# A change to a kernel

A Trainium2 kernel in raw Bass. Each change is traced through the code before it is run; then its result is given, and at the end why.

## The inputs

From the reference program:

~~~python
kernel_name = 'mk_adaln_ffn_d1_seqx_r8_2f0212'
~~~

The reference program's inputs, by name, type and shape:

~~~text
x: float32 [128, 32, 512]
itok_B_78_3631: int32 [128]
L0_cond_log_dt: float32 [32]
L0_cond_C: float32 [32, 64, 2]
L0_cond_log_A_real: float32 [32, 64]
L0_cond_A_imag: float32 [32, 64]
L0_cond_D: float32 [32]
L0_ffn_gate_w: float32 [1376, 512]
L0_ffn_up_w: float32 [1376, 512]
L0_ffn_down_w: float32 [512, 1376]
L0_ffn_gate_w_scale: float32 []
L0_ffn_up_w_scale: float32 []
L0_ffn_down_w_scale: float32 []
L0_ffn_gate_in_scale: float32 []
L0_ffn_up_in_scale: float32 []
L0_ffn_down_in_scale: float32 []
~~~

## The kernel

This version passes the check below. Parts that the changes do not touch are left out, as marked.

~~~python
from contextlib import ExitStack
import math
import numpy as np
import concourse.bass as bass
from concourse import mybir
F32 = mybir.dt.float32
F32R = mybir.dt.float32r
BF16 = mybir.dt.bfloat16
I32 = mybir.dt.int32
ALU = mybir.AluOpType
ACT = mybir.ActivationFunctionType
P = 128
B, C, L = 128, 32, 512
N = 64
I = 1376
HB = 4
NBLK = C // HB
TOK = HB * B
LB = L // P
CH = -(-I // P)
TAIL = I - (CH - 1) * P
PAIRS = (CH + 1) // 2
KA, KB = 16, 32
M = KB + KA
JC = C // 2
FIRST = 2
LEN0, UNIT, STEPS = M + 1, M + 1 + 4, M + 1 + 4 + KA
CONSTS = STEPS + M
PADK = P - 1
ROW = 640
K_GROUPS = [slice(0, FIRST), slice(FIRST, 6), slice(6, JC)]
WARM = (7, 7)
EARLY, MIDDLE = 2 * P, 5 * P
READ = 1
EMPTY = 2
UP20 = 2.0 ** 20
DOWN20 = 2.0 ** -20
FLOOR = 1.5 * 2.0 ** -6
TOP = 448.0 * 2.0 ** -20
MAGIC = 1.5 * 2.0 ** 23
LOG2E = 1.4426950408889634
LN2_HI = 0.693145751953125
LN2_LO = 0.6931471805599453 - LN2_HI
INV_2PI = 1.0 / (2 * math.pi)
TURN = 6.283185
PI2_1 = 6.28125
PI2_2 = 2 * math.pi - PI2_1
PI_IN = 3.1415925
def width(c):
    return P if c < CH - 1 else TAIL
def pair_rows(e):
    return (P, 2) if e < PAIRS - 1 else (TAIL, 1)
def adaln_ffn_kernel(nc, xT, xn, params, scales, wg_d, wu_d, wd_d, out):
    kpad = nc.dram_tensor("kpad_scratch", (C, ROW), F32, kind="Internal")
    toep_d = bass.AP(kpad, 0, [[HB * ROW, NBLK], [1, P], [ROW, HB], [1, L]])
    with ExitStack() as ctx:
        def sb(name, shape, dt=F32):
            return ctx.enter_context(nc.sbuf_tensor(name, shape, dt))
        def sem(name):
            return ctx.enter_context(nc.semaphore(name))
        def bank(name):
            return ctx.enter_context(nc.psum_tensor(name, [P, 512], F32))
# ... lines 63 to 71 left out
        dsk, cst = prm[:, 5 * JC:6 * JC], prm[:, 6 * JC:]
        scl, leni = sl[:, 0:6], sl[:, 6:].bitcast(I32)
        lenf = sb("lenf", [P, B])
        mask = sb("mask", [P, LB, B])
        fac = sb("fac", [P, 10])
        R_GATE, R_UP, S_GATE, S_UP, S_DOWN, R_DOWN, T_UP, D_GATE, D_UP = range(9)
        sm = sb("sm", [P, 40, JC])
        zrow = sb("zrow", [C, P])
        toep = [sb(f"toep{i}", [P, HB, L]) for i in range(2)]
# ... lines 81 to 92 left out
        def inside(tile, lo, *shape):
            flat = tile[:].rearrange("p a b -> p (a b)")
            flat = flat if flat.dtype == F32 else flat.bitcast(F32)
            flat = flat[:, lo:lo + math.prod(shape)]
            if len(shape) == 3:
                return flat.rearrange("p (j t m) -> p j t m", t=shape[1], m=shape[2])
            return flat.rearrange("p (j m) -> p j m", m=shape[1])
        turns, whole = inside(res[0], 0, JC, M), inside(res[0], JC * M, JC, M)
        wave = inside(res[1], 0, JC, 2, M)
        dec = inside(hq[0], 0, JC, M)
# ... lines 103 to 106 left out
        params_in, scales_in = sem("params_in"), sem("scales_in")
# ... lines 108 to 113 left out
        xlast_in = sem("xlast_in")
        chain = sem("chain")
        zeros_set, zeros_in, k_stored = sem("zeros_set"), sem("zeros_in"), [sem(f"k_stored{i}") for i in range(len(K_GROUPS))]
        toep_first = [sem(f"toep_first{h}") for h in range(HB)]
        dec_arg_ready, dec_ready = sem("dec_arg_ready"), sem("dec_ready")
        angle_ready, sines_ready = sem("angle_ready"), sem("sines_ready")
        turns_ready, abs_turns_ready, wave_ready = sem("turns_ready"), sem("abs_turns_ready"), sem("wave_ready")
        g_ready, scales_ready, fac_ready = sem("g_ready"), sem("scales_ready"), sem("fac_ready")
# ... lines 122 to 127 left out
        down_ready, out_done, last_done = sem("down_ready"), sem("out_done"), sem("last_done")
        stored = sem("stored")
        def at_least(eng, s, v):
            if not (isinstance(v, int) and v <= 0):
                eng.wait_ge(s, v)
        def k_in_bank(i, half):
            js = K_GROUPS[i]
            bank, lo = (down_ps, gate_ps, down_ps)[i][half], (0, 0, 2 * KB)[i]
            return bank[0:KA, lo:lo + (js.stop - js.start) * KB].rearrange("p (j b) -> p j b", b=KB)
        def rows_of_k(i, half):
            return krow[:].rearrange("p (j f) b -> p j f b", f=2)[:, K_GROUPS[i], half]
        def last_bank(t, cols):
            return gate_ps[0] if cols.start else (y_ps[0], y_ps[1], down_ps[0], down_ps[1])[t]
        block = ctx.enter_context(nc.Block())
        @block.sync
        def _(sp):
            sp.dma_start(prm[:], params).then_inc(params_in, 16)
            sp.dma_start(sl[:], scales).then_inc(scales_in, 16)
            sp.wait_ge(zeros_set, 1)
            sp.dma_start(bass.AP(kpad, 0, [[ROW, C], [1, PADK]]), zrow[:, 0:PADK]).then_inc(zeros_in, 16)
            def load_x_t(g, par):
                sp.dma_start(xt[par][:], xT[g]).then_inc(xt_in[par], 16)
            def load_toep(g, par):
                sp.dma_start(toep[par][:], toep_d[g]).then_inc(conv_in[par], 16)
            def copy_x(g, par):
                sp.dma_start(out[:, bass.ts(g, HB), :], xn[:, bass.ts(g, HB), :]).then_inc(copied[par], 16)
            load_x_t(0, 0)
            load_x_t(1, 1)
            def store_k(b):
                lo, n = 2 * K_GROUPS[b].start, 2 * (K_GROUPS[b].stop - K_GROUPS[b].start)
                sp.wait_ge(k_copied, 2 * (b + 1))
                sp.dma_start(bass.AP(kpad, lo * ROW + PADK, [[KB, KA], [ROW, n], [1, KB]]),
                             krow[:, lo:lo + n, :]).then_inc(k_stored[b], 16)
            store_k(0)
            sp.wait_ge(zeros_in, 16)
            sp.wait_ge(k_stored[0], 16)
            for h in range(HB):
                sp.dma_start(toep[0][:, h], toep_d[0, :, h]).then_inc(toep_first[h], 16)
            store_k(1)
            sp.wait_ge(k_stored[1], 16)
            load_toep(1, 1)
            store_k(2)
            def next_conv(g, par):
                at_least(sp, y_ready, HB * (g - 1))
                load_x_t(g, par)
                load_toep(g, par)
            sp.wait_ge(y_ready, HB)
            load_x_t(2, 0)
            sp.wait_ge(k_stored[2], 16)
            load_toep(2, 0)
            copy_x(0, 0)
            next_conv(3, 1)
            copy_x(1, 1)
            with sp.Fori(0, (NBLK - 4) // 2) as j:
                for par in range(2):
                    at_least(sp, added[par], 16 * (j + 1))
                    copy_x(2 * j + 2 + par, par)
                    next_conv(2 * j + 4 + par, par)
            sp.wait_ge(added[0], 16 * (NBLK // 2 - 1))
            copy_x(NBLK - 2, 0)
            sp.wait_ge(y_ready, HB * (NBLK - 1))
            sp.dma_start(xt[0][:], xn[:, HB * (NBLK - 1):HB * NBLK, :]).then_inc(xlast_in, 16)
            for t, part, cols in LAST_PARTS:
                sp.wait_ge(last_done, t + part + 1)
                sp.dma_start(out[:, HB * (NBLK - 1) + t, cols], xt[0][:, t, cols]).then_inc(stored, 16)
            sp.wait_ge(stored, 16 * len(LAST_PARTS))
        @block.gpsimd
        def _(pool):
            nc.gpsimd.memset(zrow[:], 0.0).then_inc(zeros_set, 1)
            pool.wait_ge(zeros_in, 16)
            pool.wait_ge(scales_in, 16)
            pool.dma_start(wg[:, :, 0:EARLY], wg_d[:, :, 0:EARLY]).then_inc(gate_in, 16)
            pool.dma_start(wu[:, :, 0:EARLY], wu_d[:, :, 0:EARLY]).then_inc(up_in, 16)
            pool.wait_ge(toep_first[HB - 1], 16)
            pool.dma_start(wg[:, :, EARLY:MIDDLE], wg_d[:, :, EARLY:MIDDLE]).then_inc(middle_in, 16)
            pool.dma_start(wu[:, :, EARLY:MIDDLE], wu_d[:, :, EARLY:MIDDLE]).then_inc(middle_in, 16)
            pool.dma_start(wg[:, :, MIDDLE:], wg_d[:, :, MIDDLE:]).then_inc(weights_in, 16)
            pool.dma_start(wu[:, :, MIDDLE:], wu_d[:, :, MIDDLE:]).then_inc(weights_in, 16)
            pool.wait_ge(conv_in[1], 16)
            pool.dma_start(wd[:, 0:CH - 1, :],
                           wd_d[0:(CH - 1) * P, :].rearrange("(k p) n -> p k n", p=P)).then_inc(down_in, 16)
            pool.dma_start(wd[0:TAIL, CH - 1, :], wd_d[(CH - 1) * P:I, :]).then_inc(down_in, 16)
            def add_to_x(g, par, half):
                at_least(pool, out_done, EMPTY + HB * (g + 1))
                at_least(pool, copied[par], 16 * (half + 1))
                pool.dma_start(out[:, bass.ts(g, HB), :], res[par][:], accum_op=ALU.add).then_inc(added[par], 16)
            add_to_x(0, 0, 0)
            with pool.Fori(0, (NBLK - 4) // 2) as j:
                add_to_x(2 * j + 1, 1, j)
                add_to_x(2 * j + 2, 0, j + 1)
            add_to_x(NBLK - 3, 1, (NBLK - 3) // 2)
            add_to_x(NBLK - 2, 0, (NBLK - 2) // 2)
            pool.wait_ge(added[0], 16 * (NBLK // 2))
            pool.wait_ge(added[1], 16 * (NBLK // 2 - 1))
        @block.scalar
        def _(act):
            act.wait_ge(dec_arg_ready, 1)
            nc.scalar.activation(dec, dec, ACT.Exp).then_inc(dec_ready, 1)
            act.wait_ge(angle_ready, 1)
            nc.scalar.activation(sm[:, 12, :], sm[:, 11, :], ACT.Sin)
            nc.scalar.activation(sm[:, 13, :], sm[:, 11, :], ACT.Sin, scale=0.5).then_inc(sines_ready, 1)
            act.wait_ge(params_in, 16)
            def waves(i):
                js = K_GROUPS[i]
                act.wait_ge(turns_ready, i + 1)
                nc.scalar.activation(whole[:, js], turns[:, js], ACT.Abs).then_inc(abs_turns_ready, 1)
                nc.scalar.activation(wave[:, js, 1], turns[:, js], ACT.Sin, scale=-TURN)
                act.wait_ge(abs_turns_ready, i + 1)
                nc.scalar.activation(wave[:, js, 0], whole[:, js], ACT.Sin, bias=cst[:, M:M + 1],
                                     scale=-TURN).then_inc(wave_ready, 1)
            def copy_k(i):
                for half in range(2):
                    act.wait_ge(k_ready, 2 * i + half + 1)
                    nc.scalar.copy(rows_of_k(i, half), k_in_bank(i, half)).then_inc(k_copied, 1)
            waves(0)
            copy_k(0)
            waves(1)
            copy_k(1)
            waves(2)
            act.wait_ge(fac_ready, 1)
            nc.scalar.activation(sil[0][:, 0:1], fac[:, 0:1], ACT.Silu)
            def scale_y(g, h):
                m = HB * g + h
                q = h % 2
                at_least(act, ym_done, m + 1)
                at_least(act, yt_done, m - 1)
                nc.scalar.activation(yv[q][:, 0, :], ym[q][:], ACT.Copy, scale=fac[:, D_GATE:D_GATE + 1])
                nc.scalar.activation(yv[q][:, 1, :], ym[q][:], ACT.Copy, scale=fac[:, D_UP:D_UP + 1])
            def magnitude_y(g, h):
                m = HB * g + h
                q = h % 2
                at_least(act, yr_done, m - 1)
                nc.scalar.activation(yc[q][:, 0, :], ym[q][:], ACT.Abs, scale=fac[:, R_GATE:R_GATE + 1])
                nc.scalar.activation(yc[q][:, 1, :], ym[q][:], ACT.Abs,
                                     scale=fac[:, R_UP:R_UP + 1]).then_inc(yscaled, 1)
            def abs_prod(m, e, n):
                w, k = pair_rows(e)
                at_least(act, prod_done, n)
                at_least(act, hr_done, m - 1)
                nc.scalar.activation(hc[e % 2][0:w, 0:k], hv[e % 2][0:w, 0:k], ACT.Abs, scale=UP20).then_inc(abs_ready, 1)
            def down_scaled(g, par, half, t):
                if t == 0:
                    at_least(act, copied[par], 16 * (half + 1))
                at_least(act, down_ready, READ + HB * g + t + 1)
                nc.scalar.activation(res[par][:, t, :], down_ps[t % 2][:], ACT.Copy,
                                     scale=fac[:, S_DOWN:S_DOWN + 1]).then_inc(out_done, 1)
            def slots(g, par, half, first, ahead):
                for c in range(CH):
                    n = CH * g + c
# ... lines 277 to 311 left out
        def _(pe):
            pe.wait_ge(params_in, 16)
            def k_of(i):
                js = K_GROUPS[i]
                pe.wait_ge(g_ready, i + 1)
                for j in range(js.start, js.stop):
                    for t in range(2):
# ... lines 319 to 325 left out
            def warm(count):
                for n in range(count):
                    nc.tensor.matmul(y_ps[n % 2][:], wg[:, 0, 0:P], wg[:, 0:2, 0:EARLY], start=True, stop=True)
            pe.wait_ge(angle_ready, 1)
            for n in range(WARM[0]):
                nc.tensor.matmul(y_ps[n % 2][:, 0:6 * JC + CONSTS], prm[:, 0:P], prm[:], start=True, stop=True)
            k_of(0)
            pe.wait_ge(gate_in, 16)
            warm(WARM[1])
            k_of(1)
            def conv(g, par, half, h, distances):
                m = HB * g + h
                if distances[0] == 0:
                    if isinstance(m, int) and m < HB:
                        pe.wait_ge(toep_first[h], 16)
                    elif h == 0:
                        at_least(pe, conv_in[par], 16 * (half + par))
                    if h == 0:
                        at_least(pe, xt_in[par], 16 * (half + 1))
                    at_least(pe, ym_done, m - 1)
                for d in distances:
                    last = nc.tensor.matmul(y_ps[h % 2][:, d * P:L], toep[par][:, h, d * P:(d + 1) * P],
                                            xt[par][:, h, 0:L - d * P], start=(d == 0), stop=(d == 2))
                if d == 2:
                    last.then_inc(y_ready, 1)
            def down_part(g, par, c):
                for s in range(HB * c, HB * (c + 1)):
# ... lines 353 to 360 left out
                    if k == CH - 1:
                        mm.then_inc(down_ready, 1)
            def by_channel(h):
                pe.wait_ge(yq_ready, h + 1)
                cols = slice(h * B, (h + 1) * B)
                for c in range(2):
                    for ps, wt, version, ready in ((gate_ps, wg, 0, gate_ready), (up_ps, wu, 1, up_ready)):
                        for k in range(LB):
                            mm = nc.tensor.matmul(ps[c][:, cols], wt[:, k, c * P:(c + 1) * P],
                                                  yq[0][:, version, k, cols], start=(k == 0), stop=(k == LB - 1))
                        if h == HB - 1:
                            mm.then_inc(ready, 1)
            def slots(g, par, half, down, ahead):
                for c in range(CH):
                    n = CH * g + c
# ... lines 376 to 419 left out
            for t, chunks, cols in ((0, range(6), full), (1, range(6), full), (0, range(6, 8), full), (1, range(6, 8), full),
# ... lines 421 to 423 left out
                for k in chunks:
                    w = width(k)
                    if t == 0:
                        pe.wait_ge(hq_ready, PAIRS * (NBLK - 1) + k // 2 + 1)
                    if t >= 2 and k == 0:
                        pe.wait_ge(out_done, EMPTY + HB * (NBLK - 1) + t - 3)
                    mm = nc.tensor.matmul(last_bank(t, cols)[:, cols], hq[1][0:w, k, t * P:(t + 1) * P],
                                          wd[0:w, k, cols], start=(k == 0), stop=(k == CH - 1))
                    if k == CH - 1:
                        mm.then_inc(down_ready, 1)
        @block.vector
        def _(dve):
            v = nc.vector
            done = [0]
            def did(ins):
                done[0] += 1
                ins.then_inc(chain, 1)
                return done[0]
            def after(tag):
                dve.wait_ge(chain, tag)
            def link(ins):
                after(did(ins))
            def s(i, n=1):
                return sm[:, i:i + n, :]
            def exp_parts(x, kf, r, q, two_k):
                link(v.tensor_scalar(x, x, -87.0, 88.0, ALU.max, ALU.min))
                link(v.tensor_scalar(kf, x, LOG2E, MAGIC, ALU.mult, ALU.add))
                link(v.tensor_scalar(kf, kf, MAGIC, None, ALU.subtract))
                link(v.scalar_tensor_tensor(r, kf, -LN2_HI, x, ALU.mult, ALU.add))
                link(v.scalar_tensor_tensor(r, kf, -LN2_LO, r, ALU.mult, ALU.add))
                link(v.tensor_scalar(q, r, 1.0 / math.factorial(7), None, ALU.mult))
                two = did(v.tensor_scalar(two_k.bitcast(I32), kf, 127.0, 2.0 ** 23, ALU.add, ALU.mult))
                for d in range(6, 0, -1):
                    last = did(v.scalar_tensor_tensor(q, q, 1.0 / math.factorial(d), r, ALU.add, ALU.mult))
                    after(last)
            v.memset(fac[:], 0.0).then_inc(out_done, EMPTY)
            dve.wait_ge(params_in, 16)
            pr = prm[:, 0:5 * JC].rearrange("p (f h) -> p f h", f=5)
            ai, cr, ci = (pr[:, i:i + 1, :] for i in (2, 3, 4))
            exp_parts(pr[:, 0:2, :], s(0, 2), s(2, 2), s(4, 2), s(6, 2))
            link(v.scalar_tensor_tensor(s(8, 2), s(4, 2), 1.0, s(6, 2), ALU.add, ALU.mult))
            dt, ar = s(8), s(9)
            decay, theta = s(14), s(15)
            x_done = did(v.scalar_tensor_tensor(decay, ar, -1.0, dt, ALU.mult, ALU.mult))
            theta_done = did(v.tensor_tensor(theta, ai, dt, ALU.mult))
            after(theta_done)
            theta_done = did(v.tensor_scalar(s(16), theta, float(KB), None, ALU.mult))
            def by_j(ap, js, m):
                return ap[:, :, js].rearrange("p o j -> p j o").broadcast_to([P, js.stop - js.start, m])
            def multipliers(js):
                return cst[:, 0:M].rearrange("p (o m) -> p o m", o=1).broadcast_to([P, js.stop - js.start, M])
            def in_steps(ap):
                return ap.rearrange("p j (t m) -> p j t m", m=KA)
            def tau_by_j(js):
                return tau[:, :, js].rearrange("p t (j o) -> p j t o", o=1).broadcast_to([P, js.stop - js.start, 3, KA])
            def steps(js):
                table = cst[:, STEPS:CONSTS].rearrange("p (o t m) -> p o t m", o=1, m=KA)
                return table.broadcast_to([P, js.stop - js.start, 3, KA])
            every = slice(0, JC)
            after(x_done)
            v.tensor_tensor(dec, by_j(decay, every, M), multipliers(every), ALU.mult).then_inc(dec_arg_ready, 1)
            thetas, kt, r, tau = s(15, 2), s(2, 2), s(10, 2), s(4, 3)
            x, kx, rx, qx, two_x, less = s(19), s(20), s(21), s(22), s(23), s(17)
            expm1, expx = s(24), s(25)
            norm, half, gre, gim = s(32), s(33), s(34), s(36)
            after(theta_done)
            a = did(v.tensor_scalar(kt, thetas, INV_2PI, MAGIC, ALU.mult, ALU.add))
            b = did(v.tensor_scalar(x, decay, -87.0, None, ALU.max))
            after(a)
            a = did(v.tensor_scalar(kt, kt, MAGIC, None, ALU.subtract))
            after(b)
            b = did(v.tensor_scalar(kx, x, LOG2E, MAGIC, ALU.mult, ALU.add))
            after(a)
            a = did(v.scalar_tensor_tensor(r, kt, -PI2_1, thetas, ALU.mult, ALU.add))
            after(b)
            b = did(v.tensor_scalar(kx, kx, MAGIC, None, ALU.subtract))
            after(a)
            a = did(v.scalar_tensor_tensor(r, kt, -PI2_2, r, ALU.mult, ALU.add))
            after(b)
            b = did(v.scalar_tensor_tensor(rx, kx, -LN2_HI, x, ALU.mult, ALU.add))
            after(a)
            v.tensor_scalar(s(4), s(10), INV_2PI, None, ALU.mult)
            a = did(v.tensor_scalar(s(5, 2), r, INV_2PI, None, ALU.mult))
            after(b)
            b = did(v.scalar_tensor_tensor(rx, kx, -LN2_LO, rx, ALU.mult, ALU.add))
            after(a)
            js = K_GROUPS[0]
            a = did(v.tensor_tensor(in_steps(turns[:, js]), tau_by_j(js), steps(js), ALU.mult))
            v.tensor_scalar(s(11), s(10), PI_IN, -PI_IN, ALU.min, ALU.max).then_inc(angle_ready, 1)
            after(b)
            b = did(v.tensor_scalar(qx, rx, 1.0 / math.factorial(7), None, ALU.mult))
            after(a)
# ... lines 516 to 518 left out
            after(a)
            v.tensor_tensor(turns[:, js], turns[:, js], whole[:, js], ALU.subtract).then_inc(turns_ready, 1)
            after(b)
            b = did(v.scalar_tensor_tensor(qx, qx, 1.0 / math.factorial(5), rx, ALU.add, ALU.mult))
            two = did(v.tensor_scalar(two_x.bitcast(I32), kx, 127.0, 2.0 ** 23, ALU.add, ALU.mult))
            after(b)
            b = did(v.scalar_tensor_tensor(qx, qx, 1.0 / math.factorial(4), rx, ALU.add, ALU.mult))
            c = did(v.scalar_tensor_tensor(norm, ar, 0.5, ar, ALU.mult, ALU.mult))
            after(b)
            b = did(v.scalar_tensor_tensor(qx, qx, 1.0 / math.factorial(3), rx, ALU.add, ALU.mult))
            c = did(v.scalar_tensor_tensor(half, ai, 0.5, ai, ALU.mult, ALU.mult))
            after(b)
            b = did(v.scalar_tensor_tensor(qx, qx, 1.0 / math.factorial(2), rx, ALU.add, ALU.mult))
            after(c)
            c = did(v.tensor_tensor(norm, norm, half, ALU.add))
            p1 = did(v.tensor_tensor(gre, ci, ai, ALU.mult))
            after(b)
            b = did(v.scalar_tensor_tensor(qx, qx, 1.0, rx, ALU.add, ALU.mult))
            after(c)
            c = did(v.reciprocal(norm, norm))
            p2 = did(v.tensor_tensor(s(35), cr, ar, ALU.mult))
            after(b)
            b = did(v.tensor_tensor(qx, qx, two_x, ALU.mult))
            q1 = did(v.tensor_tensor(gim, cr, ai, ALU.mult))
            one = did(v.tensor_scalar(less, two_x, -1.0, None, ALU.add))
            q2 = did(v.tensor_tensor(s(37), ci, ar, ALU.mult))
            after(one)
            b = did(v.tensor_tensor(expm1, qx, less, ALU.add))
            p1 = did(v.tensor_tensor(gre, gre, s(35), ALU.subtract))
            after(q2)
            q1 = did(v.tensor_tensor(gim, gim, s(37), ALU.add))
            after(b)
            b = did(v.tensor_scalar(expx, expm1, 1.0, None, ALU.add))
            after(q1)
            p1 = did(v.tensor_tensor(gre, gre, norm, ALU.mult))
            q1 = did(v.tensor_tensor(gim, gim, norm, ALU.mult))
            dve.wait_ge(sines_ready, 1)
            sr, si = s(26), s(27)
            after(max(b, p1, q1))
            a = did(v.scalar_tensor_tensor(sr, s(13), -2.0, s(13), ALU.mult, ALU.mult))
            i_done = did(v.tensor_tensor(si, s(12), expx, ALU.mult))
            after(a)
            a = did(v.tensor_tensor(sr, sr, expx, ALU.mult))
            after(i_done)
            m2 = did(v.tensor_tensor(s(29), gim, si, ALU.mult))
            after(a)
            a = did(v.tensor_tensor(sr, sr, expm1, ALU.add))
            m4 = did(v.tensor_tensor(s(31), gre, si, ALU.mult))
            after(a)
            m1 = did(v.tensor_tensor(s(28), gre, sr, ALU.mult))
            m3 = did(v.tensor_tensor(s(30), gim, sr, ALU.mult))
            after(max(m1, m2))
            v.tensor_tensor(s(38), s(28), s(29), ALU.add)
            after(max(m3, m4))
            a = did(v.tensor_tensor(s(39), s(31), s(30), ALU.subtract))
            dve.wait_ge(dec_ready, 1)
            def pair_by_j(ap, js, m):
                n = js.stop - js.start
                return ap[:, :, js].rearrange("p (o t) j -> p j t o", t=1).broadcast_to([P, n, 2, m])
            def g_of(i):
                js = K_GROUPS[i]
                n = js.stop - js.start
                dve.wait_ge(wave_ready, i + 1)
                after(a)
                w = did(v.tensor_tensor(wave[:, js], wave[:, js],
                                        dec[:, js].rearrange("p j (t m) -> p j t m", t=1).broadcast_to([P, n, 2, M]),
                                        ALU.mult))
                after(w)
                v.tensor_tensor(gu[:, js], wave[:, js, :, KB:], pair_by_j(s(38), js, KA), ALU.mult)
                w = did(v.tensor_tensor(gv[:, js], wave[:, js, :, KB:], pair_by_j(s(39), js, KA), ALU.mult))
                after(w)
                v.tensor_tensor(gk[:, js, 0], gu[:, js, 0], gv[:, js, 1], ALU.add)
                v.tensor_tensor(gk[:, js, 1], gv[:, js, 0], gu[:, js, 1], ALU.subtract).then_inc(g_ready, 1)
            def f(i):
                return fac[:, i:i + 1]
            def sc(i):
                return scl[:, i:i + 1]
            g_of(0)
            dve.wait_ge(scales_in, 16)
            js = K_GROUPS[1]
            w = did(v.tensor_tensor(in_steps(turns[:, js]), tau_by_j(js), steps(js), ALU.mult))
            v.reciprocal(f(R_GATE), sc(0))
            v.reciprocal(f(R_UP), sc(1))
            v.reciprocal(f(R_DOWN), sc(2)).then_inc(down_ready, READ)
            after(w)
            w = did(v.tensor_scalar(whole[:, js], turns[:, js], MAGIC, MAGIC, ALU.add, ALU.subtract))
            v.scalar_tensor_tensor(f(S_GATE), sc(0), UP20, sc(3), ALU.mult, ALU.mult)
            v.tensor_tensor(f(T_UP), sc(1), sc(4), ALU.mult)
            after(w)
            v.tensor_tensor(turns[:, js], turns[:, js], whole[:, js], ALU.subtract).then_inc(turns_ready, 1)
            js = K_GROUPS[2]
            w = did(v.tensor_tensor(in_steps(turns[:, js]), tau_by_j(js), steps(js), ALU.mult))
            link(v.scalar_tensor_tensor(f(S_DOWN), sc(2), UP20, sc(5), ALU.mult, ALU.mult))
            v.tensor_tensor(f(S_UP), f(T_UP), f(R_DOWN), ALU.mult)
            after(w)
            w = did(v.tensor_scalar(whole[:, js], turns[:, js], MAGIC, MAGIC, ALU.add, ALU.subtract))
            v.tensor_scalar(f(D_GATE), f(R_GATE), DOWN20, None, ALU.mult)
            v.tensor_scalar(f(D_UP), f(R_UP), DOWN20, None, ALU.mult).then_inc(fac_ready, 1)
            w = did(v.tensor_copy(lenf[:], leni))
            g_of(1)
            v.tensor_tensor(turns[:, js], turns[:, js], whole[:, js], ALU.subtract).then_inc(turns_ready, 1)
            after(w)
            for k in range(LB):
                last = v.tensor_scalar(mask[:, k, :], lenf[:], cst[:, LEN0 + k:LEN0 + k + 1], None, ALU.is_gt)
            last.then_inc(scales_ready, 1)
            g_of(2)
            dve.wait_ge(scales_ready, 1)
            def mask_y(g, h):
                m = HB * g + h
                q = h % 2
                at_least(dve, y_ready, m + 1)
                at_least(dve, yscaled, m - 1)
                v.tensor_tensor(ym[q][:], y_ps[q][:], mask[:].rearrange("p k b -> p (k b)"),
                                ALU.mult).then_inc(ym_done, 1)
            def sum_y(g, h):
                m = HB * g + h
                q = h % 2
                at_least(dve, yscaled, m + 1)
                v.scalar_tensor_tensor(yt[q][:], yc[q][:], FLOOR, yv[q][:], ALU.max, ALU.add).then_inc(yt_done, 1)
            def yq_of(par, h):
                return yq[par][:, :, :, h * B:(h + 1) * B].rearrange("p v k b -> p (v k) b")
# ... lines 640 to 647 left out
            def clip_y(g, par, h):
                at_least(dve, yr_done, HB * g + h + 1)
                v.tensor_scalar(yq_of(par, h), yq_of(par, h), TOP, -TOP, ALU.min, ALU.max).then_inc(yq_ready, 1)
# ... lines 651 to 658 left out
            def rounded_sum(m, e):
                w, k = pair_rows(e)
                at_least(dve, abs_ready, m + 1)
                at_least(dve, hr_done, m - 1)
                v.scalar_tensor_tensor(ht[e % 2][0:w, 0:k], hc[e % 2][0:w, 0:k], FLOOR, hv[e % 2][0:w, 0:k],
                                       ALU.max, ALU.add).then_inc(t_done, 1)
# ... lines 665 to 671 left out
            def clip(m, par, e):
                w, k = pair_rows(e)
                at_least(dve, hr_done, m + 1)
                part = hq[par][0:w, 2 * e:2 * e + k, :]
                v.tensor_scalar(part, part, TOP, -TOP, ALU.min, ALU.max).then_inc(hq_ready, 1)
            def residual(t, ps, part, cols):
                if t == 0:
                    dve.wait_ge(xlast_in, 16)
                dve.wait_ge(down_ready, READ + HB * (NBLK - 1) + t + part + 1)
                v.scalar_tensor_tensor(xt[0][:, t, cols], ps[:, cols], f(S_DOWN), xt[0][:, t, cols],
                                       ALU.mult, ALU.add).then_inc(last_done, 1)
# ... lines 683 to 753 left out
CONV_PLAN = {
# ... lines 755 to 758 left out
MASK_PLAN = {9: (2, 0), 0: (1, 1), 3: (1, 2), 5: (1, 3)}
SCALE_PLAN = {0: (1, 0), 1: (1, 1), 4: (1, 2), 6: (1, 3)}
MAGNITUDE_PLAN = {1: (1, 0), 2: (1, 1), 5: (1, 2), 7: (1, 3)}
SUM_PLAN = {2: 0, 3: 1, 6: 2, 8: 3}
ROUND_PLAN = {3: 0, 4: 1, 7: 2, 9: 3}
CLIP_PLAN = {3: 0, 4: 1, 7: 2, 9: 3}
OUT_SLOTS = [3, 6, 9, 10]
LAST_PARTS = [(0, 0, slice(0, L)), (1, 0, slice(0, L)), (2, 0, slice(0, L)),
              (HB - 1, 0, slice(0, L // 2)), (HB - 1, 1, slice(L // 2, L))]
def trig_constants():
    t = np.zeros((P, CONSTS), np.float32)
    t[:, 0:KB] = np.arange(KB)
    t[:, KB:M] = KB * np.arange(KA)
    t[:, M] = math.pi / 2
    t[:, LEN0:UNIT] = np.arange(P)[:, None] + P * np.arange(LB)[None, :]
    t[:, STEPS:] = np.concatenate([np.arange(KB), np.arange(KA)])
    t[0, UNIT] = t[N, UNIT] = 1.0
    return t
def kernel(**inputs):
    import concourse.bacc as bacc
    from concourse.bass_utils import run_bass_kernel_spmd
    a = {k: np.asarray(v) for k, v in inputs.items()}
    x = a["x"]
    xt = x.transpose(1, 2, 0).reshape(NBLK, HB, LB, P, B)[:, :, :, ::-1, :]
    xt = xt.transpose(0, 3, 1, 2, 4).reshape(NBLK, P, HB, L)
    def by_channel(z):
        return z.reshape(JC, 2, N).transpose(1, 2, 0).reshape(P, JC)
    log_dt = np.broadcast_to(a["L0_cond_log_dt"][:, None], (C, N))
    params = np.concatenate([by_channel(z) for z in (
        log_dt, a["L0_cond_log_A_real"], a["L0_cond_A_imag"], a["L0_cond_C"][..., 0], a["L0_cond_C"][..., 1],
        np.broadcast_to(a["L0_cond_D"][:, None], (C, N)))] + [trig_constants()], axis=1)
    scales = np.stack([a[f"L0_ffn_{n}"].reshape(()) for n in
                       ("gate_in_scale", "up_in_scale", "down_in_scale", "gate_w_scale", "up_w_scale", "down_w_scale")])
    lengths = a["itok_B_78_3631"].astype(np.int32).view(np.float32)
    scales = np.broadcast_to(np.concatenate([scales.astype(np.float32), lengths])[None, :], (P, 6 + B))
    def by_k(w):
        return w.T.reshape(LB, P, I).transpose(1, 0, 2)
    arrays = {
        "in_xT": xt, "in_x": x, "in_params": params, "in_scales": scales,
        "in_gate": by_k(a["L0_ffn_gate_w"]), "in_up": by_k(a["L0_ffn_up_w"]), "in_down": a["L0_ffn_down_w"].T,
    }
    nc = bacc.Bacc("TRN2", target_bir_lowering=False, num_devices=1)
    arrays = {k: np.ascontiguousarray(z) for k, z in arrays.items()}
    args = [nc.dram_tensor(k, z.shape, mybir.dt.from_np(z.dtype), kind="ExternalInput").ap() for k, z in arrays.items()]
    args.append(nc.dram_tensor("out", (B, C, L), F32, kind="ExternalOutput").ap())
    adaln_ffn_kernel(nc, *args)
    r = run_bass_kernel_spmd(nc, [arrays], core_ids=[0])
    return r.results[0]["out"]
~~~

## The check

Each version is built for the chip and then run in the instruction-level simulator with its race detector on. The run must end, and the outputs must be finite and agree with the reference within bounds. A version can fail by a data race, a semaphore race, a deadlock, NaN or inf, wrong values, a read of memory that it has not written, or a refusal by the build. The simulator fills memory that was never written with NaN and refuses most reads of bytes that still belong to an earlier tile.

## Change 1, to the kernel above

~~~diff
--- before.py
+++ after.py
@@ -21,6 +21,7 @@
 TAIL = I - (CH - 1) * P
 PAIRS = (CH + 1) // 2
 KA, KB = 16, 32
+ANGLE, DECAY, SIN, SIN_HALF = 13, 14, 3, 7
 M = KB + KA
 JC = C // 2
 FIRST = 2
@@ -29,7 +30,7 @@
 PADK = P - 1
 ROW = 640
 K_GROUPS = [slice(0, FIRST), slice(FIRST, 6), slice(6, JC)]
-WARM = (7, 7)
+WARM = (5, 14)
 EARLY, MIDDLE = 2 * P, 5 * P
 READ = 1
 EMPTY = 2
@@ -114,8 +115,9 @@
         xlast_in = sem("xlast_in")
         chain = sem("chain")
         zeros_set, zeros_in, k_stored = sem("zeros_set"), sem("zeros_in"), [sem(f"k_stored{i}") for i in range(len(K_GROUPS))]
+        toep_head = sem("toep_head")
         toep_first = [sem(f"toep_first{h}") for h in range(HB)]
-        dec_arg_ready, dec_ready = sem("dec_arg_ready"), sem("dec_ready")
+        decay_ready, dec_ready = sem("decay_ready"), sem("dec_ready")
         angle_ready, sines_ready = sem("angle_ready"), sem("sines_ready")
         turns_ready, abs_turns_ready, wave_ready = sem("turns_ready"), sem("abs_turns_ready"), sem("wave_ready")
         g_ready, scales_ready, fac_ready = sem("g_ready"), sem("scales_ready"), sem("fac_ready")
@@ -161,7 +163,9 @@
             store_k(0)
             sp.wait_ge(zeros_in, 16)
             sp.wait_ge(k_stored[0], 16)
-            for h in range(HB):
+            sp.dma_start(toep[0][:, 0, 0:P], toep_d[0, :, 0, 0:P]).then_inc(toep_head, 16)
+            sp.dma_start(toep[0][:, 0, P:], toep_d[0, :, 0, P:]).then_inc(toep_first[0], 16)
+            for h in range(1, HB):
                 sp.dma_start(toep[0][:, h], toep_d[0, :, h]).then_inc(toep_first[h], 16)
             store_k(1)
             sp.wait_ge(k_stored[1], 16)
@@ -221,12 +225,17 @@
             pool.wait_ge(added[1], 16 * (NBLK // 2 - 1))
         @block.scalar
         def _(act):
-            act.wait_ge(dec_arg_ready, 1)
-            nc.scalar.activation(dec, dec, ACT.Exp).then_inc(dec_ready, 1)
+            def decays(i):
+                js = K_GROUPS[i]
+                for j in range(js.start, js.stop):
+                    last = nc.scalar.activation(dec[:, j], cst[:, 0:M], ACT.Exp, scale=sm[:, DECAY, j:j + 1])
+                last.then_inc(dec_ready, 1)
+            act.wait_ge(params_in, 16)
+            act.wait_ge(decay_ready, 1)
+            decays(0)
             act.wait_ge(angle_ready, 1)
-            nc.scalar.activation(sm[:, 12, :], sm[:, 11, :], ACT.Sin)
-            nc.scalar.activation(sm[:, 13, :], sm[:, 11, :], ACT.Sin, scale=0.5).then_inc(sines_ready, 1)
-            act.wait_ge(params_in, 16)
+            nc.scalar.activation(sm[:, SIN, :], sm[:, ANGLE, :], ACT.Sin)
+            nc.scalar.activation(sm[:, SIN_HALF, :], sm[:, ANGLE, :], ACT.Sin, scale=0.5).then_inc(sines_ready, 1)
             def waves(i):
                 js = K_GROUPS[i]
                 act.wait_ge(turns_ready, i + 1)
@@ -240,12 +249,14 @@
                     act.wait_ge(k_ready, 2 * i + half + 1)
                     nc.scalar.copy(rows_of_k(i, half), k_in_bank(i, half)).then_inc(k_copied, 1)
             waves(0)
+            decays(1)
+            decays(2)
             copy_k(0)
-            waves(1)
-            copy_k(1)
-            waves(2)
             act.wait_ge(fac_ready, 1)
             nc.scalar.activation(sil[0][:, 0:1], fac[:, 0:1], ACT.Silu)
+            waves(1)
+            waves(2)
+            copy_k(1)
             def scale_y(g, h):
                 m = HB * g + h
                 q = h % 2
@@ -337,13 +348,15 @@
                 m = HB * g + h
                 if distances[0] == 0:
                     if isinstance(m, int) and m < HB:
-                        pe.wait_ge(toep_first[h], 16)
+                        pe.wait_ge(toep_first[h] if h else toep_head, 16)
                     elif h == 0:
                         at_least(pe, conv_in[par], 16 * (half + par))
                     if h == 0:
                         at_least(pe, xt_in[par], 16 * (half + 1))
                     at_least(pe, ym_done, m - 1)
                 for d in distances:
+                    if d == 1 and isinstance(m, int) and m == 0:
+                        pe.wait_ge(toep_first[0], 16)
                     last = nc.tensor.matmul(y_ps[h % 2][:, d * P:L], toep[par][:, h, d * P:(d + 1) * P],
                                             xt[par][:, h, 0:L - d * P], start=(d == 0), stop=(d == 2))
                 if d == 2:
@@ -445,71 +458,97 @@
                 after(did(ins))
             def s(i, n=1):
                 return sm[:, i:i + n, :]
-            def exp_parts(x, kf, r, q, two_k):
-                link(v.tensor_scalar(x, x, -87.0, 88.0, ALU.max, ALU.min))
-                link(v.tensor_scalar(kf, x, LOG2E, MAGIC, ALU.mult, ALU.add))
-                link(v.tensor_scalar(kf, kf, MAGIC, None, ALU.subtract))
-                link(v.scalar_tensor_tensor(r, kf, -LN2_HI, x, ALU.mult, ALU.add))
-                link(v.scalar_tensor_tensor(r, kf, -LN2_LO, r, ALU.mult, ALU.add))
-                link(v.tensor_scalar(q, r, 1.0 / math.factorial(7), None, ALU.mult))
-                two = did(v.tensor_scalar(two_k.bitcast(I32), kf, 127.0, 2.0 ** 23, ALU.add, ALU.mult))
-                for d in range(6, 0, -1):
-                    last = did(v.scalar_tensor_tensor(q, q, 1.0 / math.factorial(d), r, ALU.add, ALU.mult))
-                    after(last)
+            def f(i):
+                return fac[:, i:i + 1]
+            def sc(i):
+                return scl[:, i:i + 1]
             v.memset(fac[:], 0.0).then_inc(out_done, EMPTY)
             dve.wait_ge(params_in, 16)
             pr = prm[:, 0:5 * JC].rearrange("p (f h) -> p f h", f=5)
-            ai, cr, ci = (pr[:, i:i + 1, :] for i in (2, 3, 4))
-            exp_parts(pr[:, 0:2, :], s(0, 2), s(2, 2), s(4, 2), s(6, 2))
-            link(v.scalar_tensor_tensor(s(8, 2), s(4, 2), 1.0, s(6, 2), ALU.add, ALU.mult))
-            dt, ar = s(8), s(9)
-            decay, theta = s(14), s(15)
-            x_done = did(v.scalar_tensor_tensor(decay, ar, -1.0, dt, ALU.mult, ALU.mult))
-            theta_done = did(v.tensor_tensor(theta, ai, dt, ALU.mult))
-            after(theta_done)
-            theta_done = did(v.tensor_scalar(s(16), theta, float(KB), None, ALU.mult))
-            def by_j(ap, js, m):
-                return ap[:, :, js].rearrange("p o j -> p j o").broadcast_to([P, js.stop - js.start, m])
-            def multipliers(js):
-                return cst[:, 0:M].rearrange("p (o m) -> p o m", o=1).broadcast_to([P, js.stop - js.start, M])
+            ai, cc = pr[:, 2:3, :], pr[:, 3:5, :]
+            dt, ar, decay = s(8), s(9), s(DECAY)
+            thetas, kt, r = s(15, 3), s(0, 3), s(10, 3)
+            x, kx, rx, qx, two_x, less = s(19), s(20), s(21), s(22), s(23), s(24)
+            expm1, expx, norm, half = s(25), s(26), s(27), s(28)
+            c_ai, c_ar, g = s(29, 2), s(31, 2), s(33, 2)
+            gre, gim = s(33), s(34)
+            sr, si, g_sr, g_si = s(35), s(36), s(29, 2), s(31, 2)
+            def both(ap):
+                return ap.broadcast_to([P, 2, JC])
+            ex, ek, er, eq, two_k = pr[:, 0:2, :], s(0, 2), s(2, 2), s(4, 2), s(6, 2)
+            e = did(v.tensor_scalar(ex, ex, -87.0, 88.0, ALU.max, ALU.min))
+            v.tensor_tensor(c_ai, cc, both(ai), ALU.mult)
+            after(e)
+            e = did(v.tensor_scalar(ek, ex, LOG2E, MAGIC, ALU.mult, ALU.add))
+            v.scalar_tensor_tensor(half, ai, 0.5, ai, ALU.mult, ALU.mult)
+            after(e)
+            e = did(v.tensor_scalar(ek, ek, MAGIC, None, ALU.subtract))
+            after(e)
+            e = did(v.scalar_tensor_tensor(er, ek, -LN2_HI, ex, ALU.mult, ALU.add))
+            after(e)
+            e = did(v.scalar_tensor_tensor(er, ek, -LN2_LO, er, ALU.mult, ALU.add))
+            v.tensor_scalar(two_k.bitcast(I32), ek, 127.0, 2.0 ** 23, ALU.add, ALU.mult)
+            after(e)
+            e = did(v.tensor_scalar(eq, er, 1.0 / math.factorial(7), None, ALU.mult))
+            dve.wait_ge(scales_in, 16)
+            v.reciprocal(f(R_GATE), sc(0))
+            after(e)
+            e = did(v.scalar_tensor_tensor(eq, eq, 1.0 / math.factorial(6), er, ALU.add, ALU.mult))
+            v.reciprocal(f(R_UP), sc(1))
+            after(e)
+            e = did(v.scalar_tensor_tensor(eq, eq, 1.0 / math.factorial(5), er, ALU.add, ALU.mult))
+            v.reciprocal(f(R_DOWN), sc(2)).then_inc(down_ready, READ)
+            after(e)
+            e = did(v.scalar_tensor_tensor(eq, eq, 1.0 / math.factorial(4), er, ALU.add, ALU.mult))
+            v.scalar_tensor_tensor(f(S_GATE), sc(0), UP20, sc(3), ALU.mult, ALU.mult)
+            after(e)
+            e = did(v.scalar_tensor_tensor(eq, eq, 1.0 / math.factorial(3), er, ALU.add, ALU.mult))
+            v.tensor_tensor(f(T_UP), sc(1), sc(4), ALU.mult)
+            after(e)
+            e = did(v.scalar_tensor_tensor(eq, eq, 1.0 / math.factorial(2), er, ALU.add, ALU.mult))
+            v.scalar_tensor_tensor(f(S_DOWN), sc(2), UP20, sc(5), ALU.mult, ALU.mult)
+            after(e)
+            e = did(v.scalar_tensor_tensor(eq, eq, 1.0, er, ALU.add, ALU.mult))
+            v.tensor_tensor(f(S_UP), f(T_UP), f(R_DOWN), ALU.mult)
+            v.tensor_scalar(f(D_GATE), f(R_GATE), DOWN20, None, ALU.mult)
+            after(e)
+            e = did(v.scalar_tensor_tensor(s(8, 2), eq, 1.0, two_k, ALU.add, ALU.mult))
+            v.tensor_scalar(f(D_UP), f(R_UP), DOWN20, None, ALU.mult).then_inc(fac_ready, 1)
+            after(e)
+            v.scalar_tensor_tensor(decay, ar, -1.0, dt, ALU.mult, ALU.mult).then_inc(decay_ready, 1)
+            a = did(v.tensor_tensor(s(15), ai, dt, ALU.mult))
+            v.tensor_tensor(s(16), ai, dt, ALU.mult)
+            after(a)
+            a = did(v.tensor_scalar(s(17), s(15), float(KB), None, ALU.mult))
+            dve.wait_ge(decay_ready, 1)
+            b = did(v.tensor_scalar(x, decay, -87.0, None, ALU.max))
             def in_steps(ap):
                 return ap.rearrange("p j (t m) -> p j t m", m=KA)
             def tau_by_j(js):
-                return tau[:, :, js].rearrange("p t (j o) -> p j t o", o=1).broadcast_to([P, js.stop - js.start, 3, KA])
+                return r[:, :, js].rearrange("p t (j o) -> p j t o", o=1).broadcast_to([P, js.stop - js.start, 3, KA])
             def steps(js):
                 table = cst[:, STEPS:CONSTS].rearrange("p (o t m) -> p o t m", o=1, m=KA)
                 return table.broadcast_to([P, js.stop - js.start, 3, KA])
-            every = slice(0, JC)
-            after(x_done)
-            v.tensor_tensor(dec, by_j(decay, every, M), multipliers(every), ALU.mult).then_inc(dec_arg_ready, 1)
-            thetas, kt, r, tau = s(15, 2), s(2, 2), s(10, 2), s(4, 3)
-            x, kx, rx, qx, two_x, less = s(19), s(20), s(21), s(22), s(23), s(17)
-            expm1, expx = s(24), s(25)
-            norm, half, gre, gim = s(32), s(33), s(34), s(36)
-            after(theta_done)
+            after(a)
             a = did(v.tensor_scalar(kt, thetas, INV_2PI, MAGIC, ALU.mult, ALU.add))
-            b = did(v.tensor_scalar(x, decay, -87.0, None, ALU.max))
+            after(b)
+            b = did(v.tensor_scalar(kx, x, LOG2E, MAGIC, ALU.mult, ALU.add))
             after(a)
             a = did(v.tensor_scalar(kt, kt, MAGIC, None, ALU.subtract))
             after(b)
-            b = did(v.tensor_scalar(kx, x, LOG2E, MAGIC, ALU.mult, ALU.add))
+            b = did(v.tensor_scalar(kx, kx, MAGIC, None, ALU.subtract))
             after(a)
             a = did(v.scalar_tensor_tensor(r, kt, -PI2_1, thetas, ALU.mult, ALU.add))
             after(b)
-            b = did(v.tensor_scalar(kx, kx, MAGIC, None, ALU.subtract))
+            b = did(v.scalar_tensor_tensor(rx, kx, -LN2_HI, x, ALU.mult, ALU.add))
             after(a)
             a = did(v.scalar_tensor_tensor(r, kt, -PI2_2, r, ALU.mult, ALU.add))
             after(b)
-            b = did(v.scalar_tensor_tensor(rx, kx, -LN2_HI, x, ALU.mult, ALU.add))
-            after(a)
-            v.tensor_scalar(s(4), s(10), INV_2PI, None, ALU.mult)
-            a = did(v.tensor_scalar(s(5, 2), r, INV_2PI, None, ALU.mult))
-            after(b)
             b = did(v.scalar_tensor_tensor(rx, kx, -LN2_LO, rx, ALU.mult, ALU.add))
             after(a)
+            v.tensor_scalar(s(ANGLE), s(10), PI_IN, -PI_IN, ALU.min, ALU.max).then_inc(angle_ready, 1)
             js = K_GROUPS[0]
             a = did(v.tensor_tensor(in_steps(turns[:, js]), tau_by_j(js), steps(js), ALU.mult))
-            v.tensor_scalar(s(11), s(10), PI_IN, -PI_IN, ALU.min, ALU.max).then_inc(angle_ready, 1)
             after(b)
             b = did(v.tensor_scalar(qx, rx, 1.0 / math.factorial(7), None, ALU.mult))
             after(a)
@@ -520,58 +559,43 @@
             v.tensor_tensor(turns[:, js], turns[:, js], whole[:, js], ALU.subtract).then_inc(turns_ready, 1)
             after(b)
             b = did(v.scalar_tensor_tensor(qx, qx, 1.0 / math.factorial(5), rx, ALU.add, ALU.mult))
-            two = did(v.tensor_scalar(two_x.bitcast(I32), kx, 127.0, 2.0 ** 23, ALU.add, ALU.mult))
+            c = did(v.scalar_tensor_tensor(norm, ar, 0.5, ar, ALU.mult, ALU.mult))
             after(b)
             b = did(v.scalar_tensor_tensor(qx, qx, 1.0 / math.factorial(4), rx, ALU.add, ALU.mult))
-            c = did(v.scalar_tensor_tensor(norm, ar, 0.5, ar, ALU.mult, ALU.mult))
+            v.tensor_tensor(c_ar, cc, both(ar), ALU.mult)
             after(b)
             b = did(v.scalar_tensor_tensor(qx, qx, 1.0 / math.factorial(3), rx, ALU.add, ALU.mult))
-            c = did(v.scalar_tensor_tensor(half, ai, 0.5, ai, ALU.mult, ALU.mult))
+            c = did(v.tensor_tensor(norm, norm, half, ALU.add))
             after(b)
             b = did(v.scalar_tensor_tensor(qx, qx, 1.0 / math.factorial(2), rx, ALU.add, ALU.mult))
-            after(c)
-            c = did(v.tensor_tensor(norm, norm, half, ALU.add))
-            p1 = did(v.tensor_tensor(gre, ci, ai, ALU.mult))
+            v.tensor_scalar(two_x.bitcast(I32), kx, 127.0, 2.0 ** 23, ALU.add, ALU.mult)
             after(b)
             b = did(v.scalar_tensor_tensor(qx, qx, 1.0, rx, ALU.add, ALU.mult))
-            after(c)
             c = did(v.reciprocal(norm, norm))
-            p2 = did(v.tensor_tensor(s(35), cr, ar, ALU.mult))
             after(b)
             b = did(v.tensor_tensor(qx, qx, two_x, ALU.mult))
-            q1 = did(v.tensor_tensor(gim, cr, ai, ALU.mult))
-            one = did(v.tensor_scalar(less, two_x, -1.0, None, ALU.add))
-            q2 = did(v.tensor_tensor(s(37), ci, ar, ALU.mult))
-            after(one)
+            v.tensor_scalar(less, two_x, -1.0, None, ALU.add)
+            v.tensor_tensor(gre, s(30), s(31), ALU.subtract)
+            c = did(v.tensor_tensor(gim, s(29), s(32), ALU.add))
+            after(b)
             b = did(v.tensor_tensor(expm1, qx, less, ALU.add))
-            p1 = did(v.tensor_tensor(gre, gre, s(35), ALU.subtract))
-            after(q2)
-            q1 = did(v.tensor_tensor(gim, gim, s(37), ALU.add))
+            dve.wait_ge(sines_ready, 1)
+            a = did(v.scalar_tensor_tensor(sr, s(SIN_HALF), -2.0, s(SIN_HALF), ALU.mult, ALU.mult))
             after(b)
             b = did(v.tensor_scalar(expx, expm1, 1.0, None, ALU.add))
-            after(q1)
-            p1 = did(v.tensor_tensor(gre, gre, norm, ALU.mult))
-            q1 = did(v.tensor_tensor(gim, gim, norm, ALU.mult))
-            dve.wait_ge(sines_ready, 1)
-            sr, si = s(26), s(27)
-            after(max(b, p1, q1))
-            a = did(v.scalar_tensor_tensor(sr, s(13), -2.0, s(13), ALU.mult, ALU.mult))
-            i_done = did(v.tensor_tensor(si, s(12), expx, ALU.mult))
-            after(a)
+            c = did(v.tensor_tensor(g, g, both(norm), ALU.mult))
+            after(b)
             a = did(v.tensor_tensor(sr, sr, expx, ALU.mult))
-            after(i_done)
-            m2 = did(v.tensor_tensor(s(29), gim, si, ALU.mult))
+            b = did(v.tensor_tensor(si, s(SIN), expx, ALU.mult))
             after(a)
             a = did(v.tensor_tensor(sr, sr, expm1, ALU.add))
-            m4 = did(v.tensor_tensor(s(31), gre, si, ALU.mult))
-            after(a)
-            m1 = did(v.tensor_tensor(s(28), gre, sr, ALU.mult))
-            m3 = did(v.tensor_tensor(s(30), gim, sr, ALU.mult))
-            after(max(m1, m2))
-            v.tensor_tensor(s(38), s(28), s(29), ALU.add)
-            after(max(m3, m4))
+            after(b)
+            b = did(v.tensor_tensor(g_si, g, both(si), ALU.mult))
+            after(a)
+            a = did(v.tensor_tensor(g_sr, g, both(sr), ALU.mult))
+            after(a)
+            v.tensor_tensor(s(38), s(29), s(32), ALU.add)
             a = did(v.tensor_tensor(s(39), s(31), s(30), ALU.subtract))
-            dve.wait_ge(dec_ready, 1)
             def pair_by_j(ap, js, m):
                 n = js.stop - js.start
                 return ap[:, :, js].rearrange("p (o t) j -> p j t o", t=1).broadcast_to([P, n, 2, m])
@@ -579,6 +603,7 @@
                 js = K_GROUPS[i]
                 n = js.stop - js.start
                 dve.wait_ge(wave_ready, i + 1)
+                dve.wait_ge(dec_ready, i + 1)
                 after(a)
                 w = did(v.tensor_tensor(wave[:, js], wave[:, js],
                                         dec[:, js].rearrange("p j (t m) -> p j t m", t=1).broadcast_to([P, n, 2, M]),
@@ -589,38 +614,26 @@
                 after(w)
                 v.tensor_tensor(gk[:, js, 0], gu[:, js, 0], gv[:, js, 1], ALU.add)
                 v.tensor_tensor(gk[:, js, 1], gv[:, js, 0], gu[:, js, 1], ALU.subtract).then_inc(g_ready, 1)
-            def f(i):
-                return fac[:, i:i + 1]
-            def sc(i):
-                return scl[:, i:i + 1]
             g_of(0)
-            dve.wait_ge(scales_in, 16)
             js = K_GROUPS[1]
             w = did(v.tensor_tensor(in_steps(turns[:, js]), tau_by_j(js), steps(js), ALU.mult))
-            v.reciprocal(f(R_GATE), sc(0))
-            v.reciprocal(f(R_UP), sc(1))
-            v.reciprocal(f(R_DOWN), sc(2)).then_inc(down_ready, READ)
+            last = did(v.tensor_copy(lenf[:], leni))
             after(w)
             w = did(v.tensor_scalar(whole[:, js], turns[:, js], MAGIC, MAGIC, ALU.add, ALU.subtract))
-            v.scalar_tensor_tensor(f(S_GATE), sc(0), UP20, sc(3), ALU.mult, ALU.mult)
-            v.tensor_tensor(f(T_UP), sc(1), sc(4), ALU.mult)
+            after(last)
+            v.tensor_scalar(mask[:, 0, :], lenf[:], cst[:, LEN0:LEN0 + 1], None, ALU.is_gt)
             after(w)
             v.tensor_tensor(turns[:, js], turns[:, js], whole[:, js], ALU.subtract).then_inc(turns_ready, 1)
             js = K_GROUPS[2]
             w = did(v.tensor_tensor(in_steps(turns[:, js]), tau_by_j(js), steps(js), ALU.mult))
-            link(v.scalar_tensor_tensor(f(S_DOWN), sc(2), UP20, sc(5), ALU.mult, ALU.mult))
-            v.tensor_tensor(f(S_UP), f(T_UP), f(R_DOWN), ALU.mult)
+            v.tensor_scalar(mask[:, 1, :], lenf[:], cst[:, LEN0 + 1:LEN0 + 2], None, ALU.is_gt)
             after(w)
             w = did(v.tensor_scalar(whole[:, js], turns[:, js], MAGIC, MAGIC, ALU.add, ALU.subtract))
-            v.tensor_scalar(f(D_GATE), f(R_GATE), DOWN20, None, ALU.mult)
-            v.tensor_scalar(f(D_UP), f(R_UP), DOWN20, None, ALU.mult).then_inc(fac_ready, 1)
-            w = did(v.tensor_copy(lenf[:], leni))
+            v.tensor_scalar(mask[:, 2, :], lenf[:], cst[:, LEN0 + 2:LEN0 + 3], None, ALU.is_gt)
+            after(w)
+            v.tensor_tensor(turns[:, js], turns[:, js], whole[:, js], ALU.subtract).then_inc(turns_ready, 1)
+            v.tensor_scalar(mask[:, 3, :], lenf[:], cst[:, LEN0 + 3:LEN0 + 4], None, ALU.is_gt).then_inc(scales_ready, 1)
             g_of(1)
-            v.tensor_tensor(turns[:, js], turns[:, js], whole[:, js], ALU.subtract).then_inc(turns_ready, 1)
-            after(w)
-            for k in range(LB):
-                last = v.tensor_scalar(mask[:, k, :], lenf[:], cst[:, LEN0 + k:LEN0 + k + 1], None, ALU.is_gt)
-            last.then_inc(scales_ready, 1)
             g_of(2)
             dve.wait_ge(scales_ready, 1)
             def mask_y(g, h):
@@ -771,7 +784,7 @@
     t[:, KB:M] = KB * np.arange(KA)
     t[:, M] = math.pi / 2
     t[:, LEN0:UNIT] = np.arange(P)[:, None] + P * np.arange(LB)[None, :]
-    t[:, STEPS:] = np.concatenate([np.arange(KB), np.arange(KA)])
+    t[:, STEPS:] = np.concatenate([np.arange(KB), np.arange(KA)]) / (2 * math.pi)
     t[0, UNIT] = t[N, UNIT] = 1.0
     return t
 def kernel(**inputs):
~~~

### Trace

1. The diff, hunk by hunk.
- Constants: `ANGLE, DECAY, SIN, SIN_HALF = 13, 14, 3, 7` name `sm` slots. `WARM` becomes (5, 14).
- Semaphores: `toep_head` is added, and `decay_ready` replaces `dec_arg_ready`.
- sync: the first `toep[0]` load is split at column P, onto `toep_head` and `toep_first[0]`.
- scalar: `dec` is now made by `decays(i)` with a pointer scale. The sines go to slots 3 and 7. Group order changes.
- tensor: the wait for h = 0 is split over two semaphores, before d = 0 and d = 1.
- vector, parameters: the exponential is written out, `fac` work is interleaved, and slots are reassigned.
- vector, coefficients: `c_ai`, `c_ar`, `g`, `g_sr`, `g_si` are two-slot operations with broadcasts.
- vector, groups: `g_of` waits on `dec_ready`, and the masks are interleaved.
- host: the `STEPS` table is divided by 2π.

2. Is the head of `toep[0]` safely split? The DMAs cover columns 0:128 and 128:512 of h = 0, on separate semaphores worth 16 each. PE waits for `toep_head` before d = 0 and for `toep_first[0]` before d = 1. The order of `distances` comes from calls that are left out, so whether d = 1 precedes d = 2 and d = 3 is not printed. For the order 0, 1, then the others, the two waits close every read.

3. Can the scalar queue deadlock? It runs decays(0), sines, waves(0), decays(1), decays(2), copy_k(0), the `fac_ready` wait, waves(1), waves(2), copy_k(1). `fac_ready` is incremented by `D_UP`, before `decay_ready`. `turns_ready` reaches 2 and 3 after `g_of(0)` and before `g_of(1)`, and `g_of(0)` needs only wave_ready 1 and dec_ready 1. copy_k(1) needs k results from g_ready 2, which follows wave_ready 2. No cycle appears in the printed lines. `k_of` is partly left out.

4. Do the new slots collide? `ek` 0-1, `er` 2-3, `eq` 4-5, `two_k` 6-7, `dt`/`ar` 8-9, `r` 10-12, ANGLE 13, DECAY 14, `thetas` 15-17, then 19 to 28 one by one, 29 to 34 in pairs, and 35 and 36. ScalarE writes slots 3 and 7 only after `angle_ready`. The last reads of `er` and `two_k` finished before the wait on `s(8, 2)` that precedes `decay`. Slot 2 is reused by `kt` after those same reads. No overlap is live.

5. Is the arithmetic unchanged? `cc` holds (cr, ci), so s29 = cr·ai, s30 = ci·ai, s31 = cr·ar, s32 = ci·ar. `gre` = s30 − s31 and `gim` = s29 + s32, as before. Later s29 = gre·sr, s30 = gim·sr, s31 = gre·si, s32 = gim·si. So s38 = s29 + s32 and s39 = s31 − s30, matching the removed formulas. `r` now holds the angle in radians and `STEPS` carries 1/(2π), replacing the removed `INV_2PI` scaling. Slots 10 and 11 are both theta and slot 12 is 32·theta, which fits table rows 0-15, 16-31 and 0-15. Values agree.

6. Who writes `dec` before it is read? `decays(i)` fills `dec[:, j]` for each j of the group from `cst[:, 0:M]`, after `params_in` and `decay_ready`. Groups 0:2, 2:6 and 6:JC cover all j. `g_of(i)` waits `dec_ready` ≥ i + 1. The increment is on the group's last activation of an in-order queue. Closed.

7. Now the vector waits. The Trainium skill's VectorE page says the DRAIN does not make a same-engine read-after-write safe and that a stale read was measured without a semaphore. So each read needs a wait or an explicit drain that orders it after its writer, for example a wait for a tag at or after its writer. Because the queue is FIFO, a tagged later instruction also covers untagged earlier ones.

8. Parameters. `ek`, `er`, `eq` each wait on the previous `e`. `two_k` is issued before the `eq` start and is covered by that tag. `R_DOWN` and `T_UP` precede tagged polynomial steps that are waited for before `S_UP`. `decay` follows `after(e)` for `s(8, 2)`, and its reader waits on `decay_ready`. s16 is covered by the tag on s17. `kt`, `r`, `kx`, `rx` alternate with their own tags. All covered.

9. `norm` and `c_ar`. `norm` is issued after the factorial-5 step, and `after(b)` on the factorial-4 step covers it before `norm + half`. The sum is covered by the tag on factorial 2 before `v.reciprocal`. `c_ar` and `two_x` are likewise covered by later waited steps before `gre` and `less`.

10. The `less` stretch, with relative chain numbers. Let the product take tag n:
`b = did(v.tensor_tensor(qx, qx, two_x, ALU.mult))` gives n.
`v.tensor_scalar(less, two_x, -1.0, None, ALU.add)` takes no tag.
`v.tensor_tensor(gre, s(30), s(31), ALU.subtract)` takes no tag.
`c = did(v.tensor_tensor(gim, s(29), s(32), ALU.add))` gives n + 1.
`after(b)` waits for n, then `b = did(v.tensor_tensor(expm1, qx, less, ALU.add))` reads s24.
Is `less` complete at n? No: it is issued after the instruction that yields n. Only n + 1 would cover it, and nothing waits for n + 1 before this read.

11. Does another wait order it? The removed code had `one = did(...)` for `less` and `after(one)`; both went. `dve.wait_ge(sines_ready, 1)` stands after the `expm1` line. `chain` is the only semaphore between writer and reader. The skill's measurement says one intervening vector operation removed the stale read on the chip, and two stand here, so the value may well be right. That is timing, not an ordering by semaphore. The write of slot 24 and its read remain unordered on every schedule.

12. The rest of the coefficients. `expx` waits for `expm1`; `g` waits for `expm1`, which covers `gre`, `gim` and `norm`. `sr * expx` waits for `expx`, and `sr` precedes it. `g_si` waits for `si`, and `g_sr` and s38/s39 wait for their inputs. Covered.

13. Masks. `lenf` is tagged `last` and waited for before mask 0; `whole` and `turns` have `after(w)`; `scales_ready` rides on mask 3 and is waited for. Covered.

14. Weighing. The arithmetic, the slots and the scalar order hold in the printed lines, and the order of `distances` is not shown. The one fault established is the read of `less` in `expm1`, behind a wait on a tag older than its writer. It needs no special schedule for a race detector to see it, and numbers would probably still come out right. The forecast is a data race on `sm` slot 24.

Verdict before the run: it fails with a data race (chance of passing: 8 in 100).

### Result

The version failed with a data race.

~~~text
RaceCondition: Single-core race (core 0)
READ(sm) without proper synchronization with prior op WRITE(sm) which is DVE instruction #57, but this READ is only synchronized with DVE instructions through #56.
Prior Instruction I-2524 : DVE TensorScalarPtr out=[dt.float32@sm_set+384:[[640, 128], [1, 16]]] in=[dt.float32@sm_set+368:[[640, 128], [1, 16]], -1] op0=AluOpType.add reverse0=False op1=AluOpType.bypass reverse1=False apply_transpose=False is_tensor_scalar_addr=False is_scalar_tensor_tensor=False is_tensor_tensor_scan=False negate_second_output=False 
Current Instruction I-2528 : DVE TensorTensor wait:S[chain]>=37 out=[dt.float32@sm_set+400:[[640, 128], [1, 16]]] in=[dt.float32@sm_set+352:[[640, 128], [1, 16]], dt.float32@sm_set+384:[[640, 128], [1, 16]]] op=AluOpType.add  update:S[chain]++1
~~~

## Trying a fix

Step 10 found this: I-2524 writes `less` (`sm` offset 384, slot 24) as DVE #57; I-2528, `expm1`, waits only for chain 37, the product, #56. `less` must precede that tagged product; this move keeps the wait and the change's interleaving.

~~~diff
--- before.py
+++ after.py
@@ -574,6 +574,6 @@
             c = did(v.reciprocal(norm, norm))
             after(b)
+            v.tensor_scalar(less, two_x, -1.0, None, ALU.add)
             b = did(v.tensor_tensor(qx, qx, two_x, ALU.mult))
-            v.tensor_scalar(less, two_x, -1.0, None, ALU.add)
             v.tensor_tensor(gre, s(30), s(31), ALU.subtract)
             c = did(v.tensor_tensor(gim, s(29), s(32), ALU.add))
~~~

With `less` issued before the product, the wait for 37 covers slots 22 and 24. Its own read of `two_x` is covered by the wait on the last polynomial step. No tag count or slot changes, and `gre` and `gim` remain covered by the wait on `expm1`. The remaining risk is a fault hidden behind this one, above all the unprinted order of `distances` against the split `toep[0]` load; the printed waits otherwise close. Chance of passing: 83 in 100.

The patched version passed the check.

The pass bears out the order, in the simulator and not on a chip: the wait before `expm1` now covers `less` as well as `qx`. The patch cures the fault. `gre` and `gim` still stand between the product and the wait, but `less` no longer does, so the change's interleaving is kept only in part. "`less` must precede that tagged product" is too strong, since waiting for the tag on `gim`, a later instruction of the same queue, would also cover it.

## Why change 1 failed

On one in-order queue of compute instructions, a wait for a tag covers the instruction that carries it and those issued before it, not those issued after. The message applies this rule, and the Trainium skill's VectorE page agrees that DRAIN does not make a same-engine read-after-write safe. Before the change, `one = did(...)` and `after(one)` protected the read. Two operations stand in between, so a chip would probably read the right value.

The trace in hindsight. Steps 10 and 11 decided it and hold.

The patched version keeps the split `toep[0]` load and the scalar order. Its pass in the simulator shows no fault from what steps 2 and 3 left open on left-out lines: the order of `distances`, which stays unprinted, and the partly unseen `k_of`. Step 14's "numbers would probably still come out right" is a guess that no run shows. No second fault showed.

To carry over. When a rewrite of a same-engine compute chain moves or untags a write, or changes a wait, check for each operand of each later read that the read is ordered after its writer, for example by a wait before the read that counts an increment by the writer or by a compute instruction issued after it on the same in-order queue.
